# DLRM tower: selected-table intake moved into the first block, per-engine work schedules split by block kind, and a per-block copy of the selected ids

A Trainium2 kernel in raw Bass, reviewed for correctness before it was run.

## The reference

~~~python
import numpy as np
import jax
import jax.numpy as jnp
def _softmax(x, axis=-1):
    return jax.nn.softmax(x, axis=axis)
def _gelu(x):
    return jax.nn.gelu(x, approximate=True)
def _silu(x):
    return jax.nn.silu(x)
def _sigmoid(x):
    return jax.nn.sigmoid(x)
def _layernorm(x, axis=-1, eps=1e-05):
    m = jnp.mean(x, axis=axis, keepdims=True)
    v = jnp.var(x, axis=axis, keepdims=True)
    return (x - m) / jnp.sqrt(v + eps)
def _scatter_add(tgt, idx, src, axis=0):
    return tgt.at[idx].add(src)
def _segment_sum(src, seg, n):
    return jax.ops.segment_sum(src, seg, n)
kernel_name = 'mk_dlrm_tower_d1_rec_r8_64a30c'
def setup_inputs(seed: int=0):
    np.random.seed(seed)
    _w = jnp.asarray
    def _rec_inputs():
        import jax
        import jax.numpy as jnp
        _tk = jax.random.key(seed)
        ids = jnp.stack([jax.random.randint(jax.random.fold_in(_tk, 200 + f), (2048,), 0, v, jnp.int32) for f, v in enumerate([1000, 1250, 1000, 125000, 1250, 12500, 1000, 1000, 12500, 12500, 1250, 1250, 1000, 1000, 12500, 1250, 12500, 12500, 1000, 12500, 1000, 12500, 1000, 1000, 1000, 1000])], axis=1)
        tbl_0 = 0.05 * jax.random.normal(jax.random.fold_in(_tk, 500 + 0), (1000, 128), jnp.float32)
        tbl_1 = 0.05 * jax.random.normal(jax.random.fold_in(_tk, 500 + 1), (1250, 128), jnp.float32)
        tbl_2 = 0.05 * jax.random.normal(jax.random.fold_in(_tk, 500 + 2), (1000, 128), jnp.float32)
        tbl_3 = 0.05 * jax.random.normal(jax.random.fold_in(_tk, 500 + 3), (125000, 128), jnp.float32)
        tbl_4 = 0.05 * jax.random.normal(jax.random.fold_in(_tk, 500 + 4), (1250, 128), jnp.float32)
        tbl_5 = 0.05 * jax.random.normal(jax.random.fold_in(_tk, 500 + 5), (12500, 128), jnp.float32)
        tbl_6 = 0.05 * jax.random.normal(jax.random.fold_in(_tk, 500 + 6), (1000, 128), jnp.float32)
        tbl_7 = 0.05 * jax.random.normal(jax.random.fold_in(_tk, 500 + 7), (1000, 128), jnp.float32)
        tbl_8 = 0.05 * jax.random.normal(jax.random.fold_in(_tk, 500 + 8), (12500, 128), jnp.float32)
        tbl_9 = 0.05 * jax.random.normal(jax.random.fold_in(_tk, 500 + 9), (12500, 128), jnp.float32)
        tbl_10 = 0.05 * jax.random.normal(jax.random.fold_in(_tk, 500 + 10), (1250, 128), jnp.float32)
        tbl_11 = 0.05 * jax.random.normal(jax.random.fold_in(_tk, 500 + 11), (1250, 128), jnp.float32)
        tbl_12 = 0.05 * jax.random.normal(jax.random.fold_in(_tk, 500 + 12), (1000, 128), jnp.float32)
        tbl_13 = 0.05 * jax.random.normal(jax.random.fold_in(_tk, 500 + 13), (1000, 128), jnp.float32)
        tbl_14 = 0.05 * jax.random.normal(jax.random.fold_in(_tk, 500 + 14), (12500, 128), jnp.float32)
        tbl_15 = 0.05 * jax.random.normal(jax.random.fold_in(_tk, 500 + 15), (1250, 128), jnp.float32)
        tbl_16 = 0.05 * jax.random.normal(jax.random.fold_in(_tk, 500 + 16), (12500, 128), jnp.float32)
        tbl_17 = 0.05 * jax.random.normal(jax.random.fold_in(_tk, 500 + 17), (12500, 128), jnp.float32)
        tbl_18 = 0.05 * jax.random.normal(jax.random.fold_in(_tk, 500 + 18), (1000, 128), jnp.float32)
        tbl_19 = 0.05 * jax.random.normal(jax.random.fold_in(_tk, 500 + 19), (12500, 128), jnp.float32)
        tbl_20 = 0.05 * jax.random.normal(jax.random.fold_in(_tk, 500 + 20), (1000, 128), jnp.float32)
        tbl_21 = 0.05 * jax.random.normal(jax.random.fold_in(_tk, 500 + 21), (12500, 128), jnp.float32)
        tbl_22 = 0.05 * jax.random.normal(jax.random.fold_in(_tk, 500 + 22), (1000, 128), jnp.float32)
        tbl_23 = 0.05 * jax.random.normal(jax.random.fold_in(_tk, 500 + 23), (1000, 128), jnp.float32)
        tbl_24 = 0.05 * jax.random.normal(jax.random.fold_in(_tk, 500 + 24), (1000, 128), jnp.float32)
        tbl_25 = 0.05 * jax.random.normal(jax.random.fold_in(_tk, 500 + 25), (1000, 128), jnp.float32)
        _rk = jax.random.fold_in(_tk, 7)
        r_dense_features = -0.000520686 + 1.00062 * jax.random.normal(jax.random.fold_in(_rk, 101), (2048, 128), jnp.float32)
        W_top1 = 0.0405887 * jax.random.normal(jax.random.fold_in(_tk, 801), (607, 512), jnp.float32)
        W_top2 = 0.0441942 * jax.random.normal(jax.random.fold_in(_tk, 802), (512, 256), jnp.float32)
        W_top3 = 0.0625 * jax.random.normal(jax.random.fold_in(_tk, 803), (256, 1), jnp.float32)
        b_top1 = jnp.zeros((512,), jnp.float32)
        b_top2 = jnp.zeros((256,), jnp.float32)
        return (r_dense_features, ids, tbl_0, tbl_1, tbl_2, tbl_3, tbl_4, tbl_5, tbl_6, tbl_7, tbl_8, tbl_9, tbl_10, tbl_11, tbl_12, tbl_13, tbl_14, tbl_15, tbl_16, tbl_17, tbl_18, tbl_19, tbl_20, tbl_21, tbl_22, tbl_23, tbl_24, tbl_25, W_top1, b_top1, W_top2, b_top2, W_top3)
    r_dense_features, ids, tbl_0, tbl_1, tbl_2, tbl_3, tbl_4, tbl_5, tbl_6, tbl_7, tbl_8, tbl_9, tbl_10, tbl_11, tbl_12, tbl_13, tbl_14, tbl_15, tbl_16, tbl_17, tbl_18, tbl_19, tbl_20, tbl_21, tbl_22, tbl_23, tbl_24, tbl_25, W_top1, b_top1, W_top2, b_top2, W_top3 = _rec_inputs()
    def _L0_rec_setup():
        import jax, jax.numpy as jnp
        import numpy as np
        B, F, D = (2048, 26, 128)
        key = jax.random.key(seed)
        k1, k2 = jax.random.split(key)
        dense_features = jax.random.normal(k1, (B, D), dtype=jnp.float32)
        sparse_values = jax.random.normal(k2, (B, F, D), dtype=jnp.float32)
        return {'dense_features': dense_features, 'sparse_values': sparse_values}
    _L0_rec_all = _L0_rec_setup()
    _L0_rec_in = {k: v for k, v in _L0_rec_all.items() if k in ()}
    del _L0_rec_all
    return {'r_dense_features': r_dense_features, 'ids': ids, 'tbl_0': tbl_0, 'tbl_1': tbl_1, 'tbl_2': tbl_2, 'tbl_3': tbl_3, 'tbl_4': tbl_4, 'tbl_5': tbl_5, 'tbl_6': tbl_6, 'tbl_7': tbl_7, 'tbl_8': tbl_8, 'tbl_9': tbl_9, 'tbl_10': tbl_10, 'tbl_11': tbl_11, 'tbl_12': tbl_12, 'tbl_13': tbl_13, 'tbl_14': tbl_14, 'tbl_15': tbl_15, 'tbl_16': tbl_16, 'tbl_17': tbl_17, 'tbl_18': tbl_18, 'tbl_19': tbl_19, 'tbl_20': tbl_20, 'tbl_21': tbl_21, 'tbl_22': tbl_22, 'tbl_23': tbl_23, 'tbl_24': tbl_24, 'tbl_25': tbl_25, 'W_top1': W_top1, 'b_top1': b_top1, 'W_top2': W_top2, 'b_top2': b_top2, 'W_top3': W_top3}
def reference(r_dense_features, ids, tbl_0, tbl_1, tbl_2, tbl_3, tbl_4, tbl_5, tbl_6, tbl_7, tbl_8, tbl_9, tbl_10, tbl_11, tbl_12, tbl_13, tbl_14, tbl_15, tbl_16, tbl_17, tbl_18, tbl_19, tbl_20, tbl_21, tbl_22, tbl_23, tbl_24, tbl_25, W_top1, b_top1, W_top2, b_top2, W_top3):
    import jax
    import jax.numpy as jnp
    def _L0_rec_ref(dense_features, sparse_values):
        import jax, jax.numpy as jnp
        import numpy as np
        B, F, D = (2048, 26, 128)
        sd = jnp.einsum('bfd,bd->bf', sparse_values, dense_features)
        ss = jnp.einsum('bfd,bgd->bfg', sparse_values, sparse_values)
        iu, ju = jnp.triu_indices(F, k=1)
        pairs = ss[:, iu, ju]
        return jnp.concatenate([dense_features, sd, pairs], axis=1)
    e = jnp.stack([tbl_0[ids[:, 0]], tbl_1[ids[:, 1]], tbl_2[ids[:, 2]], tbl_3[ids[:, 3]], tbl_4[ids[:, 4]], tbl_5[ids[:, 5]], tbl_6[ids[:, 6]], tbl_7[ids[:, 7]], tbl_8[ids[:, 8]], tbl_9[ids[:, 9]], tbl_10[ids[:, 10]], tbl_11[ids[:, 11]], tbl_12[ids[:, 12]], tbl_13[ids[:, 13]], tbl_14[ids[:, 14]], tbl_15[ids[:, 15]], tbl_16[ids[:, 16]], tbl_17[ids[:, 17]], tbl_18[ids[:, 18]], tbl_19[ids[:, 19]], tbl_20[ids[:, 20]], tbl_21[ids[:, 21]], tbl_22[ids[:, 22]], tbl_23[ids[:, 23]], tbl_24[ids[:, 24]], tbl_25[ids[:, 25]]], axis=1)
    z = _L0_rec_ref(r_dense_features, e)
    z = z.reshape(z.shape[0], -1)
    h = jnp.concatenate([z, r_dense_features], axis=1)
    h = jnp.maximum(h @ W_top1 + b_top1, 0.0)
    h = jnp.maximum(h @ W_top2 + b_top2, 0.0)
    y = h @ W_top3
    return y
_drawn_inputs = setup_inputs
def setup_inputs(seed=0):
    import zlib
    import numpy as np
    out = dict(_drawn_inputs(seed))
    spreads = {'b_top1': (0.0, 0.1), 'b_top2': (0.0, 0.1)}
    factors = {}
    for name, (base, spread) in spreads.items():
        noise = np.random.default_rng([zlib.crc32(name.encode()), seed]).standard_normal(out[name].shape)
        drawn = base * np.exp(spread * noise) if base else spread * noise
        out[name] = jnp.asarray(drawn.astype(out[name].dtype))
    for name, factor in factors.items():
        out[name] = (out[name] * factor).astype(out[name].dtype)
    return out
~~~

## The kernel before

This version passed the check below.

~~~python
from contextlib import ExitStack
import numpy as np
import concourse.bass as bass
import concourse.mybir as mybir
ALU = mybir.AluOpType
ACT = mybir.ActivationFunctionType
F32 = mybir.dt.float32
F32R = mybir.dt.float32r
F16 = mybir.dt.float16
I32 = mybir.dt.int32
P = 128
TABLES = 26
FIELDS = TABLES + 1
SLOTS = 32
TILES_PER_BLOCK = 4
BLOCK = TILES_PER_BLOCK * P
QUAD = 4
GROUPS = P // QUAD
BATCH = 4
BATCHES = GROUPS // BATCH
COLS = FIELDS - 1
PAIRS = FIELDS * (FIELDS - 1) // 2
CHUNKS = 3
PC = PAIRS // CHUNKS
assert PC * CHUNKS == PAIRS and PC <= P
SELECTED = [7, 12, 13, 22, 23, 24, 25]
NS = len(SELECTED)
SELECTED_ROWS = 1000
CELLS = 8
CP = SELECTED_ROWS // CELLS
RING = 4
def in_runs(fields, longest):
    out = []
    for f in fields:
        if out and out[-1][-1] == f - 1 and len(out[-1]) < longest:
            out[-1].append(f)
        else:
            out.append([f])
    return out
LOTS = in_runs([t + 1 for t in range(TABLES) if t not in SELECTED], 4)
SELECTED_RUNS = in_runs([t + 1 for t in SELECTED], NS)
NL = len(LOTS)
WORK = {
    (0, 0): ("s", 0), (0, 2): ("s", 1), (0, 4): ("s", 2),
    (1, 0): ("r", 0), (1, 2): ("s", 3), (1, 4): ("r", 1),
    (2, 0): ("r", 2), (2, 1): ("s", 4), (2, 3): ("r", 3), (2, 4): ("s", 5),
    (3, 0): ("r", 4), (3, 1): ("s", 6), (3, 3): ("r", 5), (3, 4): ("r", 6),
}
def pair_runs():
    runs, at = [], 0
    for f in range(FIELDS - 1):
        g = f + 1
        while g < FIELDS:
            n = min(FIELDS - g, PC - at % PC)
            runs.append((f, g, n, at // PC, at % PC))
            at += n
            g += n
    assert at == PAIRS
    return runs
RUNS = pair_runs()
def dlrm_tower(nc, r_dense_features, ids, tables, W_top1, b_top1, W_top2, b_top2, W_top3, out):
    B = r_dense_features.shape[0]
    N1, N2 = W_top1.shape[1], W_top2.shape[1]
    TILES = B // P
    BLOCKS = TILES // TILES_PER_BLOCK
    C1, C2 = N1 // P, N2 // P
    assert B == BLOCKS * BLOCK and W_top1.shape[0] == 2 * P + PAIRS
    assert all(tables[t].shape[0] == SELECTED_ROWS == CP * CELLS for t in SELECTED)
    ids_v = ids.rearrange("(p t) f -> p t f", p=P)
    x_v = r_dense_features.rearrange("(p t) d -> p (t d)", p=P)
    out_v = out.rearrange("(p t) o -> p (t o)", p=P)
    gram_dram = nc.dram_tensor("gram_dram", [P, COLS * P], F32, kind="Internal").ap()
    gram_by_field = gram_dram.rearrange("(i f) (g s) -> f g i s", i=QUAD, g=COLS)
    with ExitStack() as ctx:
        def sb(name, shape, dt=F32):
            return ctx.enter_context(nc.sbuf_tensor(name, shape, dt))
        def pb(name, shape):
            return ctx.enter_context(nc.psum_tensor(name, shape, F32))
        def sem(name):
            return ctx.enter_context(nc.semaphore(name))
        ids_all = sb("ids_all", [P, TILES, TABLES], I32)
        ids_now = sb("ids_now", [P, TILES_PER_BLOCK, TABLES], I32)
        ids_half = sb("ids_half", [P, NS, TILES], F16)
        row_int = sb("row_int", [P, CELLS], I32)
        row_of = sb("row_of", [P, CELLS])
        xT = sb("xT", [P, BLOCKS, BLOCK])
        rows = sb("rows", [P, 2, TABLES - NS, P])
        raw = sb("raw", [P, 2, CELLS * P])
        table_hi = sb("table_hi", [P, NS, CELLS, P], F32R)
        table_lo = sb("table_lo", [P, NS, CELLS, P], F32R)
        spread = sb("spread", [P, 2, BLOCK], F16)
        onehot = sb("onehot", [P, RING, BLOCK], F32R)
        chosen = sb("chosen", [P, 2, NS, BLOCK])
        eT = sb("eT", [P, 2, GROUPS, QUAD, SLOTS])
        gram = sb("gram", [P, COLS, TILES_PER_BLOCK, GROUPS])
        pairs = sb("pairs", [P, CHUNKS, QUAD, P])
        w1d = sb("w1d", [P, N1])
        w1p = sb("w1p", [P, CHUNKS, N1])
        w2 = sb("w2", [P, C1, N2])
        w3 = sb("w3", [P, C2])
        b1 = sb("b1", [P, C1])
        b2 = sb("b2", [P, C2])
        h1T = sb("h1T", [P, C1, BLOCK])
        h2T = sb("h2T", [P, C2, BLOCK])
        y_all = sb("y_all", [P, TILES])
        ident = sb("ident", [P, P])
        ident_half = sb("ident_half", [P, P], F16)
        x_rows = gram[:, :, :, :].rearrange("p g t q -> p (g t q)")[:, 0:TILES * P]
        w1x = h1T[:, 0:2, :]
        turned = [pb(f"turned{i}", [P, 4, P]) for i in range(2)]
        product = [pb(f"product{i}", [P, 512]) for i in range(2)]
        layer_ps = [pb(f"layer_ps{i}", [P, 512]) for i in range(2)]
        spread_ps = pb("spread_ps", [P, TILES_PER_BLOCK, P])
        chosen_ps = pb("chosen_ps", [P, 512])
        ids_in = sem("ids_in")
        x_in = sem("x_in")
        w_in = sem("w_in")
        raw_in = [sem(f"raw_in{i}") for i in range(2)]
        ident_clear = sem("ident_clear")
        ident_ready = sem("ident_ready")
        row_int_ready = sem("row_int_ready")
        row_of_ready = sem("row_of_ready")
        ident_half_ready = sem("ident_half_ready")
        ids_half_ready = sem("ids_half_ready")
        ids_copied = sem("ids_copied")
        table_hi_ready = sem("table_hi_ready")
        table_lo_ready = sem("table_lo_ready")
        landed = [[sem(f"landed{i}_{n}") for n in range(NL)] for i in range(2)]
        lots_turned = sem("lots_turned")
        pads_clear = sem("pads_clear")
        w1d_ready = sem("w1d_ready")
        xT_filled = [sem("xT_filled_dve"), sem("xT_filled_act")]
        spread_ready = sem("spread_ready")
        spread_out = sem("spread_out")
        onehots_made = sem("onehots_made")
        onehots_used = sem("onehots_used")
        chosen_out = sem("chosen_out")
        eT_filled = [sem("eT_filled_dve"), sem("eT_filled_act")]
        eT_rest = sem("eT_rest")
        products_ready = sem("products_ready")
        products_out = [sem("products_out_dve"), sem("products_out_act")]
        gram_stored = sem("gram_stored")
        gram_free = sem("gram_free")
        pairs_in = sem("pairs_in")
        layer_ready = sem("layer_ready")
        layer_out = [sem("layer_out_dve"), sem("layer_out_act")]
        out_done = sem("out_done")
        pool_passed = sem("pool_passed")
        sp_passed = sem("sp_passed")
        LOTS_PER_BLOCK = NL * TILES_PER_BLOCK
        BATCHES_PER_BLOCK = BATCHES * TILES_PER_BLOCK
        CELLS_PER_BLOCK = NS * CELLS
        LAYERS = C1 + C2 + 1
        DVE_LAYERS, ACT_LAYERS = (LAYERS + 1) // 2, LAYERS // 2
        WEIGHTS = 7
        assert LOTS_PER_BLOCK % 2 == 0
        row_slot = {f: n for n, f in enumerate(f for lot in LOTS for f in lot)}
        def wait(eng, semaphore, b, per_block, more):
            if isinstance(b, int) and per_block * b + more <= 0:
                return
            eng.wait_ge(semaphore, b * per_block + more)
        def lots_of(j, who):
            return [n for n in range(NL) if (NL * j + n) % 2 == who]
        def by_member(samples):
            return samples.rearrange("p (i t q) -> p i t q", i=QUAD, q=GROUPS)
        def all_blocks(eng, steps):
            steps(0, False, True)
            with eng.Fori(1, BLOCKS - 1) as b:
                steps(b, True, True)
            steps(BLOCKS - 1, True, False)
        block = ctx.enter_context(nc.Block())
        @block.sync
        def _(sp):
            sp.dma_start(ids_all[:, :, :], ids_v).then_inc(ids_in, 16)
            sp.dma_start(x_rows, x_v).then_inc(x_in, 16)
            for k, t in enumerate(SELECTED):
                if k >= 2:
                    sp.wait_ge(table_hi_ready, k - 1)
                    sp.wait_ge(table_lo_ready, k - 1)
                sp.dma_start(raw[0:CP, k % 2, :], tables[t].rearrange("(p c) d -> p (c d)", p=CP))\
                  .then_inc(raw_in[k % 2], 16)
            sp.dma_start(w1x[:, 0, :], W_top1[0:P, :]).then_inc(w_in, 16)
            sp.dma_start(w1x[:, 1, :], W_top1[P + PAIRS:2 * P + PAIRS, :]).then_inc(w_in, 16)
            sp.dma_start(w1p[0:PC, :, :], W_top1[P:P + PAIRS, :].rearrange("(c p) n -> p c n", p=PC))\
              .then_inc(w_in, 16)
            sp.dma_start(w2[:, :, :], W_top2.rearrange("(c p) n -> p c n", p=P)).then_inc(w_in, 16)
            sp.dma_start(w3[:, :], W_top3.rearrange("(c p) o -> p (c o)", p=P),
                         allow_slow_non_contiguous=True).then_inc(w_in, 16)
            sp.dma_start(b1[:, :], b_top1.rearrange("(c p) -> p c", p=P),
                         allow_slow_non_contiguous=True).then_inc(w_in, 16)
            sp.dma_start(b2[:, :], b_top2.rearrange("(c p) -> p c", p=P),
                         allow_slow_non_contiguous=True).then_inc(w_in, 16)
            def steps(b, before, after):
                if before:
                    wait(sp, layer_ready, b, LAYERS, C1 + 1 - LAYERS)
                    sp.sem_inc(sp_passed, 1)
                for who in range(2):
                    wait(sp, products_out[who], b, BATCHES_PER_BLOCK, BATCHES_PER_BLOCK)
                sp.sem_inc(sp_passed, 1)
                sp.dma_start(gram_dram, gram[:, :, :, :].rearrange("p g t q -> p (g t q)"))\
                  .then_inc(gram_stored, 16)
                wait(sp, gram_stored, b, 16, 16)
                sp.sem_inc(gram_free, 1)
                for f, g, n, c, row in RUNS:
                    sp.dma_start(pairs[row:row + n, c, :, :], gram_by_field[f, g - 1:g - 1 + n, :, :])\
                      .then_inc(pairs_in, 16)
            all_blocks(sp, steps)
            sp.wait_ge(layer_out[0], BLOCKS * DVE_LAYERS + 1)
            sp.dma_start(out_v, y_all[:, :]).then_inc(out_done, 16)
            sp.wait_ge(out_done, 16)
        @block.gpsimd
        def _(pool):
            nc.gpsimd.memset(ident[:, :], 0.0).then_inc(ident_clear, 1)
            pool.wait_ge(ident_clear, 1)
            nc.gpsimd.affine_select(out=ident[:, :], in_=ident[:, :], compare_op=ALU.not_equal, fill=1.0,
                                    base=0, pattern=[[-1, P]], channel_multiplier=1).then_inc(ident_ready, 1)
            nc.gpsimd.iota(row_int[:, :], pattern=[[1, CELLS]], base=0, channel_multiplier=CELLS)\
              .then_inc(row_int_ready, 1)
            pool.wait_ge(ids_in, 16)
            def steps(b, before, after):
                for j in range(TILES_PER_BLOCK):
                    wait(pool, lots_turned, b, LOTS_PER_BLOCK, BLOCKS + NL * (j - 3))
                    nc.gpsimd.tensor_copy(ids_now[:, j, :], ids_all[:, bass.ds(b * TILES_PER_BLOCK + j, 1), :])\
                      .then_inc(ids_copied, 1)
                    for n, lot in enumerate(LOTS):
                        if n == 0:
                            wait(pool, ids_copied, b, TILES_PER_BLOCK, j + 1)
                        wait(pool, lots_turned, b, LOTS_PER_BLOCK, BLOCKS + NL * (j - 2) + n + 1)
                        pool.sem_inc(pool_passed, 1)
                        for f in lot:
                            nc.gpsimd.indirect_dma_start(
                                out=rows[:, j % 2, row_slot[f], :], out_offset=None, in_=tables[f - 1],
                                in_offset=bass.IndirectOffsetOnAxis(ap=ids_now[:, j, f - 1:f], axis=0),
                            ).then_inc(landed[j % 2][n], 16)
            steps(0, False, True)
            with pool.Fori(1, BLOCKS) as b:
                steps(b, True, True)
        def copy_lot(eng, copy, who, b, j, n):
            if n == lots_of(j, who)[0]:
                wait(eng, products_ready, b, BATCHES_PER_BLOCK, BATCHES * (j - 1))
            f0, k = LOTS[n][0], len(LOTS[n])
            wait(eng, lots_turned, b, LOTS_PER_BLOCK, BLOCKS + NL * j + n + 1)
            copy(eT[:, j % 2, :, :, f0:f0 + k].rearrange("p q i f -> p i q f"),
                 turned[who][:, 0:k, :].rearrange("p f (i q) -> p i q f", i=QUAD)).then_inc(eT_filled[who], 1)
        def copy_products(eng, copy, who, b, j):
            if j == 0 and not (isinstance(b, int) and b == 0):
                wait(eng, gram_free, b, 1, 0)
            for m in range(BATCHES):
                wait(eng, products_ready, b, BATCHES_PER_BLOCK, j * BATCHES + m + 1)
                for i in (2 * who, 2 * who + 1):
                    part = slice(SLOTS * i, SLOTS * (i + 1))
                    src = product[m % 2][part, 0:BATCH * QUAD * COLS]\
                        .rearrange("p (k i g) -> p k i g", k=BATCH, i=QUAD)[:, :, i, :]
                    dst = gram[part, :, j, m * BATCH:(m + 1) * BATCH].rearrange("p g k -> p k g")
                    last = copy(dst, src)
                last.then_inc(products_out[who], 1)
        def result_of(c):
            if c < C1:
                return by_member(h1T[:, c, :]), b1[:, c:c + 1]
            return h2T[:, c - C1, :].rearrange("p (t i q) -> p i t q", i=QUAD, q=GROUPS), b2[:, c - C1:c - C1 + 1]
        @block.vector
        def _(dve):
            nc.vector.memset(eT[:, :, :, :, FIELDS:SLOTS].rearrange("p t q i f -> p (t q i) f"), 0.0)\
              .then_inc(pads_clear, 1)
            dve.wait_ge(row_int_ready, 1)
            nc.vector.tensor_copy(row_of[:, :], row_int[:, :]).then_inc(row_of_ready, 1)
            dve.wait_ge(ident_ready, 1)
            nc.vector.tensor_copy(ident_half[:, :], ident[:, :]).then_inc(ident_half_ready, 1)
            dve.wait_ge(ids_in, 16)
            for k, t in enumerate(SELECTED):
                nc.vector.tensor_copy(ids_half[:, k, :], ids_all[:, :, t]).then_inc(ids_half_ready, 1)
            dve.wait_ge(row_of_ready, 1)
            for k in range(0, BLOCKS, 2):
                dve.wait_ge(lots_turned, k + 1)
                nc.vector.tensor_copy(xT[:, k, :].rearrange("p (i t q) -> p t i q", i=QUAD, q=GROUPS),
                                      turned[0][:, :, :].rearrange("p t (i q) -> p t i q", i=QUAD))\
                  .then_inc(xT_filled[0], 1)
            for who in range(2):
                dve.wait_ge(xT_filled[who], BLOCKS // 2)
            def make_onehots(b, k, cells):
                for c in cells:
                    if c == 0:
                        wait(dve, spread_out, b, NS, k + 1)
                    wait(dve, onehots_used, b, CELLS_PER_BLOCK, k * CELLS + c + 1 - RING)
                    nc.vector.tensor_scalar(onehot[:, c % RING, :], spread[:, k % 2, :], row_of[:, c:c + 1], None,
                                            ALU.is_equal).then_inc(onehots_made, 1)
            def select(b, k):
                make_onehots(b, k, range(RING, CELLS))
                if k + 1 < NS:
                    make_onehots(b, k + 1, range(RING))
            for k in range(NS):
                dve.wait_ge(table_hi_ready, k + 1)
                nc.vector.tensor_tensor(table_lo[0:CP, k, :, :].rearrange("p c d -> p (c d)"), raw[0:CP, k % 2, :],
                                        table_hi[0:CP, k, :, :].rearrange("p c d -> p (c d)").bitcast(F32),
                                        ALU.subtract).then_inc(table_lo_ready, 1)
                if k == 0:
                    make_onehots(0, 0, range(RING))
                select(0, k)
            dve.wait_ge(w_in, 16 * WEIGHTS)
            nc.vector.tensor_tensor(w1d[:, :], w1x[:, 0, :], w1x[:, 1, :], ALU.add).then_inc(w1d_ready, 1)
            dve.wait_ge(w1d_ready, 1)
            def steps(b, before, after):
                if after:
                    make_onehots(b + 1, 0, range(RING))
                for j in range(TILES_PER_BLOCK):
                    for n in range(NL):
                        if n in lots_of(j, 0):
                            copy_lot(dve, nc.vector.tensor_copy, 0, b, j, n)
                        if n == 0:
                            wait(dve, products_ready, b, BATCHES_PER_BLOCK, BATCHES * (j - 1))
                            if j == 0:
                                wait(dve, chosen_out, b, NS, NS)
                            nc.vector.tensor_copy(
                                eT[:, j % 2, :, :, 0].rearrange("p q i -> p i q"),
                                xT[:, bass.ds(b, 1), :].rearrange("p o (i t q) -> p (o t) i q", i=QUAD, q=GROUPS)[:, j, :, :],
                            )
                            k = 0
                            for run in SELECTED_RUNS:
                                for f in run:
                                    last = nc.vector.tensor_copy(
                                        eT[:, j % 2, :, :, f].rearrange("p q i -> p i q"),
                                        chosen[:, bass.ds(b % 2, 1), k, j * P:(j + 1) * P]
                                        .rearrange("p o (i q) -> p (o i) q", i=QUAD))
                                    k += 1
                            last.then_inc(eT_rest, 1)
                        kind, c = WORK.get((j, n), (None, 0))
                        if kind == "s" and after:
                            select(b + 1, c)
                        if kind == "r" and before and c % 2 == 0:
                            result(b - 1, c)
                    copy_products(dve, nc.vector.tensor_copy, 0, b, j)
            def result(b, c):
                wait(dve, layer_ready, b, LAYERS, c + 2)
                if c < C1 + C2:
                    dst, bias = result_of(c)
                    nc.vector.tensor_scalar(dst, by_member(layer_ps[0][:, :]), bias, 0.0, ALU.add, ALU.max)\
                      .then_inc(layer_out[0], 1)
                else:
                    nc.vector.tensor_copy(y_all[:, bass.ds(b * TILES_PER_BLOCK, TILES_PER_BLOCK)],
                                          layer_ps[0][:, 0:TILES_PER_BLOCK]).then_inc(layer_out[0], 1)
            all_blocks(dve, steps)
            for c in range(0, LAYERS, 2):
                result(BLOCKS - 1, c)
        @block.scalar
        def _(act):
            for k in range(1, BLOCKS, 2):
                act.wait_ge(lots_turned, k + 1)
                nc.scalar.copy(xT[:, k, :].rearrange("p (i t q) -> p t i q", i=QUAD, q=GROUPS),
                               turned[1][:, :, :].rearrange("p t (i q) -> p t i q", i=QUAD))\
                  .then_inc(xT_filled[1], 1)
            def copy_spread(b, k):
                wait(act, spread_ready, b, NS, k + 1)
                wait(act, onehots_made, b, CELLS_PER_BLOCK, (k - 1) * CELLS)
                nc.scalar.copy(spread[:, k % 2, :], spread_ps[:, :, :].rearrange("p t s -> p (t s)"))\
                  .then_inc(spread_out, 1)
            def copy_chosen(b, k):
                wait(act, onehots_used, b, CELLS_PER_BLOCK, (k + 1) * CELLS)
                if k == 0:
                    wait(act, eT_rest, b, TILES_PER_BLOCK, -TILES_PER_BLOCK)
                nc.scalar.copy(chosen[:, bass.ds(b % 2, 1), k, :].rearrange("p o s -> p (o s)"),
                               chosen_ps[:, :]).then_inc(chosen_out, 1)
            def select(b, k):
                if k + 1 < NS:
                    copy_spread(b, k + 1)
                copy_chosen(b, k)
            def split(k):
                act.wait_ge(raw_in[k % 2], 16 * (k // 2 + 1))
                nc.scalar.copy(table_hi[0:CP, k, :, :].rearrange("p c d -> p (c d)"), raw[0:CP, k % 2, :])\
                  .then_inc(table_hi_ready, 1)
            copy_spread(0, 0)
            split(0)
            for k in range(NS):
                if k + 1 < NS:
                    split(k + 1)
                select(0, k)
            act.wait_ge(w_in, 16 * WEIGHTS)
            def result(b, c):
                wait(act, layer_ready, b, LAYERS, c + 2)
                dst, bias = result_of(c)
                nc.scalar.activation(dst, by_member(layer_ps[1][:, :]), ACT.Relu, bias=bias)\
                  .then_inc(layer_out[1], 1)
            def steps(b, before, after):
                if after:
                    copy_spread(b + 1, 0)
                for j in range(TILES_PER_BLOCK):
                    for n in range(NL):
                        if n in lots_of(j, 1):
                            copy_lot(act, nc.scalar.copy, 1, b, j, n)
                        kind, c = WORK.get((j, n), (None, 0))
                        if kind == "s" and after:
                            select(b + 1, c)
                        if kind == "r" and before and c % 2 == 1:
                            result(b - 1, c)
                    copy_products(act, nc.scalar.copy, 1, b, j)
            all_blocks(act, steps)
            for c in range(1, LAYERS, 2):
                result(BLOCKS - 1, c)
        @block.tensor
        def _(pe):
            for who in range(2):
                pe.sem_inc(layer_out[who], 1)
            pe.sem_inc(layer_ready, 1)
            pe.wait_ge(ident_ready, 1)
            pe.wait_ge(x_in, 16)
            for k in range(BLOCKS):
                if k >= 2:
                    pe.wait_ge(xT_filled[k % 2], k // 2)
                for t in range(TILES_PER_BLOCK):
                    T = k * TILES_PER_BLOCK + t
                    last = nc.tensor.transpose(turned[k % 2][:, t, :], x_rows[:, T * P:(T + 1) * P], ident[:, :])
                last.then_inc(lots_turned, 1)
            for who in range(2):
                pe.wait_ge(xT_filled[who], BLOCKS // 2)
            def spread_ids(b, k):
                wait(pe, spread_out, b, NS, k)
                for t in range(TILES_PER_BLOCK):
                    column = ids_half[:, k, bass.ds(b * TILES_PER_BLOCK + t, 1)]
                    last = nc.tensor.matmul(spread_ps[:, t, :], column.broadcast_to([P, P]), ident_half[:, :],
                                            start=True, stop=True)
                last.then_inc(spread_ready, 1)
            def select(b, k):
                if k + 1 < NS:
                    spread_ids(b, k + 1)
                wait(pe, chosen_out, b, NS, k)
                for c in range(CELLS):
                    wait(pe, onehots_made, b, CELLS_PER_BLOCK, k * CELLS + c + 1)
                    for part in (table_hi, table_lo):
                        last = nc.tensor.matmul(chosen_ps[:, :], part[0:CP, k, c, :], onehot[0:CP, c % RING, :],
                                                start=(c == 0 and part is table_hi),
                                                stop=(c == CELLS - 1 and part is table_lo))
                    last.then_inc(onehots_used, 1)
            def transpose_lot(b, j, n):
                lot = LOTS[n]
                wait(pe, landed[j % 2][n], b, 32 * len(lot), 16 * len(lot) * (j // 2 + 1))
                who, before = (NL * j + n) % 2, (NL * j + n) // 2
                wait(pe, eT_filled[who], b, LOTS_PER_BLOCK // 2, before)
                for k, f in enumerate(lot):
                    last = nc.tensor.transpose(turned[who][:, k, :], rows[:, j % 2, row_slot[f], :], ident[:, :])
                last.then_inc(lots_turned, 1)
            def multiply(b, j):
                for who in range(2):
                    wait(pe, eT_filled[who], b, LOTS_PER_BLOCK // 2, sum(len(lots_of(t, who)) for t in range(j + 1)))
                wait(pe, eT_rest, b, TILES_PER_BLOCK, j + 1)
                for m in range(BATCHES):
                    for who in range(2):
                        wait(pe, products_out[who], b, BATCHES_PER_BLOCK, j * BATCHES + m - 1)
                    for k in range(BATCH):
                        q = m * BATCH + k
                        last = nc.tensor.matmul(product[m % 2][:, k * QUAD * COLS:(k + 1) * QUAD * COLS],
                                                eT[:, j % 2, q, :, :].rearrange("p i f -> p (i f)"),
                                                eT[:, j % 2, q, :, 1:FIELDS], start=True, stop=True)
                    last.then_inc(products_ready, 1)
            def result(b, c):
                done = {0: DVE_LAYERS, 1: ACT_LAYERS}
                if c < C1:
                    wait(pe, layer_out[c % 2], b, done[c % 2], c // 2 + 1)
                    units = slice(c * P, (c + 1) * P)
                    nc.tensor.matmul(layer_ps[c % 2][:, :], w1d[:, units],
                                     xT[:, bass.ds(b, 1), :].rearrange("p o s -> p (o s)"), start=True, stop=False)
                    if c == 0:
                        wait(pe, pairs_in, b, 16 * len(RUNS), 16 * len(RUNS))
                    for k in range(CHUNKS):
                        last = nc.tensor.matmul(layer_ps[c % 2][:, :], w1p[0:PC, k, units],
                                                pairs[0:PC, k, :, :].rearrange("p i s -> p (i s)"),
                                                start=False, stop=(k == CHUNKS - 1))
                elif c < C1 + C2:
                    for who in range(2):
                        most = C1 // 2 if who != c % 2 else c // 2
                        wait(pe, layer_out[who], b, done[who], most + 1)
                    for k in range(C1):
                        last = nc.tensor.matmul(layer_ps[c % 2][:, :], w2[:, k, (c - C1) * P:(c - C1 + 1) * P],
                                                h1T[:, k, :], start=(k == 0), stop=(k == C1 - 1))
                else:
                    for who in range(2):
                        wait(pe, layer_out[who], b, done[who], (C1 + C2) // 2 + 1)
                    for t in range(TILES_PER_BLOCK):
                        for k in range(C2):
                            last = nc.tensor.matmul(layer_ps[0][:, t:t + 1], h2T[:, k, t * P:(t + 1) * P],
                                                    w3[:, k:k + 1], start=(k == 0), stop=(k == C2 - 1))
                last.then_inc(layer_ready, 1)
            pe.wait_ge(ident_half_ready, 1)
            pe.wait_ge(ids_half_ready, NS)
            spread_ids(0, 0)
            for k in range(NS):
                pe.wait_ge(table_hi_ready, k + 1)
                pe.wait_ge(table_lo_ready, k + 1)
                select(0, k)
            pe.wait_ge(pads_clear, 1)
            pe.wait_ge(w_in, 16 * WEIGHTS)
            pe.wait_ge(w1d_ready, 1)
            def steps(b, before, after):
                if after:
                    spread_ids(b + 1, 0)
                for j in range(TILES_PER_BLOCK):
                    for n in range(NL):
                        transpose_lot(b, j, n)
                        kind, c = WORK.get((j, n), (None, 0))
                        if kind == "s" and after:
                            select(b + 1, c)
                        if kind == "r" and before:
                            result(b - 1, c)
                    multiply(b, j)
            all_blocks(pe, steps)
            for c in range(LAYERS):
                result(BLOCKS - 1, c)
    return nc
def kernel(**inputs):
    import concourse.bacc as bacc
    from concourse.bass_utils import run_bass_kernel_spmd
    names = ["r_dense_features", "ids"] + [f"tbl_{t}" for t in range(TABLES)] + \
            ["W_top1", "b_top1", "W_top2", "b_top2", "W_top3"]
    nc = bacc.Bacc("TRN2", target_bir_lowering=False, num_devices=1)
    arrays, aps = {}, {}
    for name in names:
        a = np.ascontiguousarray(inputs[name])
        arrays[f"in_{name}"] = a
        aps[name] = nc.dram_tensor(f"in_{name}", a.shape, mybir.dt.from_np(a.dtype), kind="ExternalInput").ap()
    out = nc.dram_tensor("out_y", [inputs["ids"].shape[0], 1], F32, kind="ExternalOutput").ap()
    dlrm_tower(nc, aps["r_dense_features"], aps["ids"], [aps[f"tbl_{t}"] for t in range(TABLES)],
               aps["W_top1"], aps["b_top1"], aps["W_top2"], aps["b_top2"], aps["W_top3"], out)
    return run_bass_kernel_spmd(nc, [arrays], core_ids=[0]).results[0]["out_y"]
~~~

## The change

The start of the kernel took in all seven selected tables before any block work began. The change spreads that intake over tile 0 of the first block, between the lot transposes, with separate schedules `FIRST`, `BETWEEN` and `LAST` that PE, DVE and ACT follow. Waits for the weights and for `w1d` move later, so their loads hide behind block 0. The ids that PE spreads now come from `ids_block`, a small buffer that DVE refills once per block, so the stationary operand has a fixed address.

~~~diff
--- before.py
+++ after.py
@@ -39,14 +39,19 @@
     return out
 LOTS = in_runs([t + 1 for t in range(TABLES) if t not in SELECTED], 4)
 SELECTED_RUNS = in_runs([t + 1 for t in SELECTED], NS)
 NL = len(LOTS)
-WORK = {
-    (0, 0): ("s", 0), (0, 2): ("s", 1), (0, 4): ("s", 2),
-    (1, 0): ("r", 0), (1, 2): ("s", 3), (1, 4): ("r", 1),
-    (2, 0): ("r", 2), (2, 1): ("s", 4), (2, 3): ("r", 3), (2, 4): ("s", 5),
-    (3, 0): ("r", 4), (3, 1): ("s", 6), (3, 3): ("r", 5), (3, 4): ("r", 6),
-}
+FIRST, BETWEEN, LAST = (
+    {(0, 0): [("t", 0)], (0, 1): [("t", 1)], (0, 2): [("t", 2), ("t", 3)], (0, 3): [("t", 4)],
+     (0, 4): [("t", 5), ("t", 6)], (1, 0): [("p", 0)], (1, 1): [("s", 0)], (1, 3): [("s", 1)],
+     (2, 0): [("s", 2)], (2, 2): [("s", 3)], (2, 4): [("s", 4)], (3, 0): [("s", 5)], (3, 2): [("s", 6)]},
+    {(0, 0): [("p", 0)], (0, 1): [("s", 0)], (0, 3): [("s", 1)], (0, 4): [("s", 2)],
+     (1, 0): [("r", 0)], (1, 2): [("s", 3)], (1, 4): [("r", 1)],
+     (2, 0): [("r", 2)], (2, 1): [("s", 4)], (2, 3): [("r", 3)], (2, 4): [("s", 5)],
+     (3, 0): [("r", 4)], (3, 1): [("s", 6)], (3, 3): [("r", 5)], (3, 4): [("r", 6)]},
+    {(1, 0): [("r", 0)], (1, 3): [("r", 1)], (2, 0): [("r", 2)], (2, 3): [("r", 3)],
+     (3, 0): [("r", 4)], (3, 2): [("r", 5)], (3, 3): [("r", 6)]},
+)
 def pair_runs():
     runs, at = [], 0
     for f in range(FIELDS - 1):
         g = f + 1
@@ -80,8 +85,9 @@
             return ctx.enter_context(nc.semaphore(name))
         ids_all = sb("ids_all", [P, TILES, TABLES], I32)
         ids_now = sb("ids_now", [P, TILES_PER_BLOCK, TABLES], I32)
         ids_half = sb("ids_half", [P, NS, TILES], F16)
+        ids_block = sb("ids_block", [P, NS, TILES_PER_BLOCK], F16)
         row_int = sb("row_int", [P, CELLS], I32)
         row_of = sb("row_of", [P, CELLS])
         xT = sb("xT", [P, BLOCKS, BLOCK])
         rows = sb("rows", [P, 2, TABLES - NS, P])
@@ -121,8 +127,9 @@
         row_int_ready = sem("row_int_ready")
         row_of_ready = sem("row_of_ready")
         ident_half_ready = sem("ident_half_ready")
         ids_half_ready = sem("ids_half_ready")
+        ids_block_ready = sem("ids_block_ready")
         ids_copied = sem("ids_copied")
         table_hi_ready = sem("table_hi_ready")
         table_lo_ready = sem("table_lo_ready")
         landed = [[sem(f"landed{i}_{n}") for n in range(NL)] for i in range(2)]
@@ -163,12 +170,12 @@
             return [n for n in range(NL) if (NL * j + n) % 2 == who]
         def by_member(samples):
             return samples.rearrange("p (i t q) -> p i t q", i=QUAD, q=GROUPS)
         def all_blocks(eng, steps):
-            steps(0, False, True)
+            steps(0, FIRST)
             with eng.Fori(1, BLOCKS - 1) as b:
-                steps(b, True, True)
-            steps(BLOCKS - 1, True, False)
+                steps(b, BETWEEN)
+            steps(BLOCKS - 1, LAST)
         block = ctx.enter_context(nc.Block())
         @block.sync
         def _(sp):
             sp.dma_start(ids_all[:, :, :], ids_v).then_inc(ids_in, 16)
@@ -189,10 +196,10 @@
             sp.dma_start(b1[:, :], b_top1.rearrange("(c p) -> p c", p=P),
                          allow_slow_non_contiguous=True).then_inc(w_in, 16)
             sp.dma_start(b2[:, :], b_top2.rearrange("(c p) -> p c", p=P),
                          allow_slow_non_contiguous=True).then_inc(w_in, 16)
-            def steps(b, before, after):
-                if before:
+            def steps(b, work):
+                if work is not FIRST:
                     wait(sp, layer_ready, b, LAYERS, C1 + 1 - LAYERS)
                     sp.sem_inc(sp_passed, 1)
                 for who in range(2):
                     wait(sp, products_out[who], b, BATCHES_PER_BLOCK, BATCHES_PER_BLOCK)
@@ -216,9 +223,9 @@
                                     base=0, pattern=[[-1, P]], channel_multiplier=1).then_inc(ident_ready, 1)
             nc.gpsimd.iota(row_int[:, :], pattern=[[1, CELLS]], base=0, channel_multiplier=CELLS)\
               .then_inc(row_int_ready, 1)
             pool.wait_ge(ids_in, 16)
-            def steps(b, before, after):
+            def steps(b):
                 for j in range(TILES_PER_BLOCK):
                     wait(pool, lots_turned, b, LOTS_PER_BLOCK, BLOCKS + NL * (j - 3))
                     nc.gpsimd.tensor_copy(ids_now[:, j, :], ids_all[:, bass.ds(b * TILES_PER_BLOCK + j, 1), :])\
                       .then_inc(ids_copied, 1)
@@ -231,11 +238,11 @@
                             nc.gpsimd.indirect_dma_start(
                                 out=rows[:, j % 2, row_slot[f], :], out_offset=None, in_=tables[f - 1],
                                 in_offset=bass.IndirectOffsetOnAxis(ap=ids_now[:, j, f - 1:f], axis=0),
                             ).then_inc(landed[j % 2][n], 16)
-            steps(0, False, True)
+            steps(0)
             with pool.Fori(1, BLOCKS) as b:
-                steps(b, True, True)
+                steps(b)
         def copy_lot(eng, copy, who, b, j, n):
             if n == lots_of(j, who)[0]:
                 wait(eng, products_ready, b, BATCHES_PER_BLOCK, BATCHES * (j - 1))
             f0, k = LOTS[n][0], len(LOTS[n])
@@ -287,48 +294,56 @@
             def select(b, k):
                 make_onehots(b, k, range(RING, CELLS))
                 if k + 1 < NS:
                     make_onehots(b, k + 1, range(RING))
-            for k in range(NS):
+            def take_in(k):
                 dve.wait_ge(table_hi_ready, k + 1)
                 nc.vector.tensor_tensor(table_lo[0:CP, k, :, :].rearrange("p c d -> p (c d)"), raw[0:CP, k % 2, :],
                                         table_hi[0:CP, k, :, :].rearrange("p c d -> p (c d)").bitcast(F32),
                                         ALU.subtract).then_inc(table_lo_ready, 1)
-                if k == 0:
-                    make_onehots(0, 0, range(RING))
                 select(0, k)
-            dve.wait_ge(w_in, 16 * WEIGHTS)
-            nc.vector.tensor_tensor(w1d[:, :], w1x[:, 0, :], w1x[:, 1, :], ALU.add).then_inc(w1d_ready, 1)
-            dve.wait_ge(w1d_ready, 1)
-            def steps(b, before, after):
-                if after:
-                    make_onehots(b + 1, 0, range(RING))
+            def take_ids(b):
+                nc.vector.tensor_copy(ids_block[:, :, :],
+                                      ids_half[:, :, bass.ds(b * TILES_PER_BLOCK, TILES_PER_BLOCK)])\
+                  .then_inc(ids_block_ready, 1)
+            def prepare(b):
+                take_ids(b)
+                make_onehots(b, 0, range(RING))
+            dve.wait_ge(ids_half_ready, NS)
+            prepare(0)
+            def fill_rest(b, j):
+                wait(dve, products_ready, b, BATCHES_PER_BLOCK, BATCHES * (j - 1))
+                if j == 0:
+                    wait(dve, chosen_out, b, NS, NS)
+                nc.vector.tensor_copy(
+                    eT[:, j % 2, :, :, 0].rearrange("p q i -> p i q"),
+                    xT[:, bass.ds(b, 1), :].rearrange("p o (i t q) -> p (o t) i q", i=QUAD, q=GROUPS)[:, j, :, :])
+                for k, f in enumerate(f for run in SELECTED_RUNS for f in run):
+                    last = nc.vector.tensor_copy(
+                        eT[:, j % 2, :, :, f].rearrange("p q i -> p i q"),
+                        chosen[:, bass.ds(b % 2, 1), k, j * P:(j + 1) * P].rearrange("p o (i q) -> p (o i) q", i=QUAD))
+                last.then_inc(eT_rest, 1)
+            def steps(b, work):
                 for j in range(TILES_PER_BLOCK):
                     for n in range(NL):
                         if n in lots_of(j, 0):
                             copy_lot(dve, nc.vector.tensor_copy, 0, b, j, n)
-                        if n == 0:
-                            wait(dve, products_ready, b, BATCHES_PER_BLOCK, BATCHES * (j - 1))
-                            if j == 0:
-                                wait(dve, chosen_out, b, NS, NS)
-                            nc.vector.tensor_copy(
-                                eT[:, j % 2, :, :, 0].rearrange("p q i -> p i q"),
-                                xT[:, bass.ds(b, 1), :].rearrange("p o (i t q) -> p (o t) i q", i=QUAD, q=GROUPS)[:, j, :, :],
-                            )
-                            k = 0
-                            for run in SELECTED_RUNS:
-                                for f in run:
-                                    last = nc.vector.tensor_copy(
-                                        eT[:, j % 2, :, :, f].rearrange("p q i -> p i q"),
-                                        chosen[:, bass.ds(b % 2, 1), k, j * P:(j + 1) * P]
-                                        .rearrange("p o (i q) -> p (o i) q", i=QUAD))
-                                    k += 1
-                            last.then_inc(eT_rest, 1)
-                        kind, c = WORK.get((j, n), (None, 0))
-                        if kind == "s" and after:
-                            select(b + 1, c)
-                        if kind == "r" and before and c % 2 == 0:
-                            result(b - 1, c)
+                        if n == 0 and (work is not FIRST or j > 0):
+                            fill_rest(b, j)
+                        for kind, c in work.get((j, n), []):
+                            if kind == "t":
+                                take_in(c)
+                            if kind == "p":
+                                prepare(b + 1)
+                            if kind == "s":
+                                select(b + 1, c)
+                            if kind == "r" and c % 2 == 0:
+                                result(b - 1, c)
+                    if work is FIRST and j == 0:
+                        fill_rest(b, j)
+                        dve.wait_ge(w_in, 16 * WEIGHTS)
+                        nc.vector.tensor_tensor(w1d[:, :], w1x[:, 0, :], w1x[:, 1, :], ALU.add)\
+                          .then_inc(w1d_ready, 1)
                     copy_products(dve, nc.vector.tensor_copy, 0, b, j)
             def result(b, c):
                 wait(dve, layer_ready, b, LAYERS, c + 2)
                 if c < C1 + C2:
@@ -368,31 +383,32 @@
                 nc.scalar.copy(table_hi[0:CP, k, :, :].rearrange("p c d -> p (c d)"), raw[0:CP, k % 2, :])\
                   .then_inc(table_hi_ready, 1)
             copy_spread(0, 0)
             split(0)
-            for k in range(NS):
-                if k + 1 < NS:
-                    split(k + 1)
-                select(0, k)
-            act.wait_ge(w_in, 16 * WEIGHTS)
             def result(b, c):
                 wait(act, layer_ready, b, LAYERS, c + 2)
                 dst, bias = result_of(c)
                 nc.scalar.activation(dst, by_member(layer_ps[1][:, :]), ACT.Relu, bias=bias)\
                   .then_inc(layer_out[1], 1)
-            def steps(b, before, after):
-                if after:
-                    copy_spread(b + 1, 0)
+            def steps(b, work):
                 for j in range(TILES_PER_BLOCK):
                     for n in range(NL):
                         if n in lots_of(j, 1):
                             copy_lot(act, nc.scalar.copy, 1, b, j, n)
-                        kind, c = WORK.get((j, n), (None, 0))
-                        if kind == "s" and after:
-                            select(b + 1, c)
-                        if kind == "r" and before and c % 2 == 1:
-                            result(b - 1, c)
+                        for kind, c in work.get((j, n), []):
+                            if kind == "t":
+                                if c + 1 < NS:
+                                    split(c + 1)
+                                select(0, c)
+                            if kind == "p":
+                                copy_spread(b + 1, 0)
+                            if kind == "s":
+                                select(b + 1, c)
+                            if kind == "r" and c % 2 == 1:
+                                result(b - 1, c)
                     copy_products(act, nc.scalar.copy, 1, b, j)
+                if work is FIRST:
+                    act.wait_ge(w_in, 16 * WEIGHTS)
             all_blocks(act, steps)
             for c in range(1, LAYERS, 2):
                 result(BLOCKS - 1, c)
         @block.tensor
@@ -412,10 +428,12 @@
             for who in range(2):
                 pe.wait_ge(xT_filled[who], BLOCKS // 2)
             def spread_ids(b, k):
                 wait(pe, spread_out, b, NS, k)
+                if k == 0:
+                    wait(pe, ids_block_ready, b, 1, 1)
                 for t in range(TILES_PER_BLOCK):
-                    column = ids_half[:, k, bass.ds(b * TILES_PER_BLOCK + t, 1)]
+                    column = ids_block[:, k, t:t + 1]
                     last = nc.tensor.matmul(spread_ps[:, t, :], column.broadcast_to([P, P]), ident_half[:, :],
                                             start=True, stop=True)
                 last.then_inc(spread_ready, 1)
             def select(b, k):
@@ -477,30 +495,32 @@
                         for k in range(C2):
                             last = nc.tensor.matmul(layer_ps[0][:, t:t + 1], h2T[:, k, t * P:(t + 1) * P],
                                                     w3[:, k:k + 1], start=(k == 0), stop=(k == C2 - 1))
                 last.then_inc(layer_ready, 1)
-            pe.wait_ge(ident_half_ready, 1)
-            pe.wait_ge(ids_half_ready, NS)
-            spread_ids(0, 0)
-            for k in range(NS):
+            def take_in(k):
                 pe.wait_ge(table_hi_ready, k + 1)
                 pe.wait_ge(table_lo_ready, k + 1)
                 select(0, k)
+            pe.wait_ge(ident_half_ready, 1)
             pe.wait_ge(pads_clear, 1)
-            pe.wait_ge(w_in, 16 * WEIGHTS)
-            pe.wait_ge(w1d_ready, 1)
-            def steps(b, before, after):
-                if after:
-                    spread_ids(b + 1, 0)
+            spread_ids(0, 0)
+            def steps(b, work):
                 for j in range(TILES_PER_BLOCK):
                     for n in range(NL):
                         transpose_lot(b, j, n)
-                        kind, c = WORK.get((j, n), (None, 0))
-                        if kind == "s" and after:
-                            select(b + 1, c)
-                        if kind == "r" and before:
-                            result(b - 1, c)
+                        for kind, c in work.get((j, n), []):
+                            if kind == "t":
+                                take_in(c)
+                            if kind == "p":
+                                spread_ids(b + 1, 0)
+                            if kind == "s":
+                                select(b + 1, c)
+                            if kind == "r":
+                                result(b - 1, c)
                     multiply(b, j)
+                if work is FIRST:
+                    pe.wait_ge(w_in, 16 * WEIGHTS)
+                    pe.wait_ge(w1d_ready, 1)
             all_blocks(pe, steps)
             for c in range(LAYERS):
                 result(BLOCKS - 1, c)
     return nc
~~~

## The check

The check is the build for the chip, then a run in the instruction-level simulator with its race detector on. The run must end, and the outputs must be finite and agree with the reference within bounds. The ways it can end:

A. it passes
B. a data race: two accesses to the same memory (SBUF, PSUM or DRAM) that nothing orders, a PSUM bank conflict among them
C. a semaphore race: a wait that different increments can meet, or an increment or clear that is not ordered with a wait and can change what the wait sees
D. deadlock or hang: instructions wait on each other for ever, whether the build finds the cycle, the simulator stops, or the run times out
E. NaN or inf turns up in an output or on the way
F. wrong values: finite, but they differ from the reference by more than the check allows
G. a read of memory that was never written or still holds another tile's data, or an access out of bounds
H. the build refuses the kernel: no space, an operand or instruction that the hardware rules do not allow, or a check of the builder such as low-precision accumulation
I. the chip stops the program with an error

## The review, before the run

Constants: `NL`=5, `BLOCKS`=4, `NS`=7, `CELLS`=8, `RING`=4. That gives 20 lots, 32 batches and 56 cells per block.

**`ids_block` (new, single buffer) deserves the least trust.** DVE writes it in `take_ids(b)`; PE reads it in `spread_ids(b, 0..6)`.
- RAW: `wait(pe, ids_block_ready, b, 1, 1)` at k=0 needs b+1. The increments are `prepare(0)`, `prepare(1)` in `FIRST`, and `prepare(b+1)` for b=1,2, four in all. The waits are 1, 2, 3, 4.
- WAR: before `take_ids(b+1)`, DVE has passed `wait(dve, spread_out, b, NS, k + 1)` for k=6, so `spread_out` is at least 7b+7. ACT raised that only after `spread_ready` 7b+7, which PE raised on the last matmul of `spread_ids(b, 6)`. DVE has also waited for `onehots_used` of at least 56b+52, which PE increments later still. Closed.
- Its source `ids_half` is guarded by the new `dve.wait_ge(ids_half_ready, NS)`.
- Index: `ids_block[:, k, t]` equals `ids_half[:, k, 4b+t]`, the old operand. Ids below 1000 are exact in F16.

**Intake interleaved with tile 0.** At `("t", c)`, ACT runs `split(c+1)` before `select(0, c)`.
- `split(c+1)` needs the raw load of table c+1, for which SP wants `table_hi_ready` and `table_lo_ready` at c. ACT has already passed `copy_chosen(0, c-1)`, so DVE is past the subtraction in `take_in(c-1)`. No cycle.
- DVE `take_in(c)` needs `table_hi_ready` at c+1, raised at slot c-1.
- PE starts cells 0..3 with one-hots made earlier; DVE makes 4..7 as `onehots_used` advances.
- On all three engines the lot transpose or copy precedes the work item at the same (j, n). `transpose_lot(0, 0, 2)` wants `eT_filled[0]`≥1, raised before t0.

**`fill_rest(0, 0)` moved to the end of tile 0.** It waits for `chosen_out`≥7, reached at t6. PE's `multiply(0, 0)` waits for `eT_rest`≥1, so fields 0 and the selected ones are written before use. Pads are covered by `pads_clear`. Tiles 1..3 and later blocks keep the n==0 position.

**Start-up.** PE `spread_ids(0, 0)` waits on `take_ids(0)`, which DVE issues before its first `spread_out` wait. No circular wait.

**`spread` slot 0 across blocks.** `copy_spread(b+1, 0)` only waits for `onehots_made`≥56(b+1)−8, yet k=6 of the previous block used the same slot. ACT's earlier `copy_chosen(b, 6)` waits for `onehots_used`≥56(b+1), which covers it in the new order too.

**`chosen`.** `copy_chosen(2, 0)` waits for `eT_rest`≥4 before reusing slot 0. For block 3 the bound is 8. Safe.

**`w1x` aliasing `h1T`.** DVE dropped its own `w1d_ready` wait. Its later write in `result` waits for `layer_ready`, which PE raises for a result only after waiting on `w1d_ready`. ACT's write of `h1T[:, 1, :]` follows the same chain. All readers of weights and biases wait for `w_in`=112 before block 1.

**Results in `LAST`.** Layer 4 needs results 0..3 from DVE and ACT, placed at (1,0) to (2,3). Result 6 at (3,3) needs ACT's result 5 at (3,2). The order is consistent.

**`gram`, `pairs`, `landed`.** SP and Pool logic is unchanged; `work is not FIRST` equals the old `before`. `x_rows` is read by PE before any product overwrites `gram`.

**PSUM.** Eight banks as before. `spread_ps` is guarded by `spread_out`, `chosen_ps` by `chosen_out`, and `turned` by `xT_filled`, then `eT_filled`.

**Space.** SBUF totals about 212,184 bytes per partition including the new 56. The Trainium skill's SBUF page gives about 208 KiB usable (212,992 bytes). It is tight but fits with 32- or 64-byte padding.

**Operands.** The DVE slice `bass.ds(b * TILES_PER_BLOCK, TILES_PER_BLOCK)` matches the [P,7,4] output. `ids_block[:, k, t:t+1]` keeps the [P,1] shape for the broadcast and is 2-byte aligned.

Chances: A 0.90, B 0.03, C 0.01, D 0.02, E 0.005, F 0.01, G 0.005, H 0.02, I 0.00.

Forecast: A

## The result

The version passed the check.

## Why

The run passed, so the build accepted the kernel, the run ended, the race detector stayed quiet and the values agreed. Which line closes which risk is read from the code; every slip below is not run.

**`ids_block`, one buffer for four blocks.** DVE refills it in `take_ids` and PE reads it in `spread_ids`.
- Read after write: `if k == 0: wait(pe, ids_block_ready, b, 1, 1)` asks for 1, 2, 3, 4. `prepare(0)`, the "p" of `FIRST` and the "p" of `BETWEEN` for b=1 and 2 supply exactly four increments.
- Write after read: before refilling, DVE has passed `wait(dve, spread_out, b, NS, k + 1)` at k=6, that is 7b+7. ACT gives that count only after `spread_ready`, which sits on PE's last matmul reading the buffer.
- Slip: place ("p", 0) before ("t", 6) in `FIRST`. DVE would wait in `make_onehots(1, 0, ...)` for `onehots_used` of 53. PE would stand at 48, waiting for `table_lo_ready` of 7, which DVE raises only later, in `take_in(6)`. Neither could move.

**`fill_rest(0, 0)`.** It needs `chosen_out` of 7, so all seven tables must be through. The guard `if n == 0 and (work is not FIRST or j > 0)` moves it behind the intake.
- PE's `multiply(0, 0)` still waits for `eT_rest` of 1, so it cannot read field 0 or the selected fields early.
- Slip: without the guard, `fill_rest(0, 0)` comes before `take_in(0)` in DVE's order. DVE would wait for ACT's `chosen_out`, ACT for PE's `spread_ready`, and PE for the first `table_lo_ready`, which DVE holds behind its own wait.

**Table intake over two `raw` slots.** SP reloads a slot after `table_hi_ready` and `table_lo_ready` reach k-1. ACT's `split(c+1)` therefore needs DVE's subtraction of table c-1. ACT has by then passed `copy_chosen(0, c-1)`, and PE could raise the `onehots_used` count for it only after `table_lo_ready` reached c. The supplier is always already past its step.

**Late weight waits.** SP issues the weights after the load of table 6, which waits for `table_hi_ready` of 5. ACT raises that in `split(4)`, inside ("t", 3). ACT's wait on `w_in` must therefore follow that split, and it stands at the end of `FIRST`.
- PE's wait on `w1d_ready` stands there too. Slip: left before `all_blocks`, PE would wait for `w1d_ready`. DVE raises it after `fill_rest(0, 0)`, which needs PE's selection. That is a deadlock.
- `w1x` lies in `h1T`. DVE no longer waits on `w1d_ready` itself, but its first `result` needs `layer_ready` of 2. PE gives that after `pe.wait_ge(w1d_ready, 1)`. ACT's first write into `h1T` hangs on the same chain.

**`spread` slot 0.** `copy_spread(b+1, 0)` waits only for 56(b+1)-8 one-hots, while k=6 of block b used the same slot. ACT's earlier `copy_chosen(b, 6)` waits for `onehots_used` of 56(b+1), so all reads are over. `FIRST` and `BETWEEN` put "p" after the previous group's last selection; `LAST` has no "p".

**Results.** `LAST` keeps the order 0 to 6 on PE, DVE and ACT, so every `layer_ready` and `layer_out` count still matches.

**Unsettled.** No run with a wait removed is shown, so the evidence does not say which waits are strictly needed. No timing is shown, so whether the intake hides behind block 0 is open.

## On a chip

No chip run is shown, and neither the timing nor the gain of the new schedule is measured. One unchanged dependence on the silicon is that DVE and ACT may read different partition halves of one `product` bank at the same time; the Trainium skill, page "PSUM — Partial Sum Buffer", reports accesses to different quadrants of one bank as clean on trn2. The other cross-engine orders traced above rest on semaphores in the code.

## The review in hindsight

The forecast was right. The deciding steps were the count for `ids_block` (increments four, waits 1 to 4, then `spread_out` of 7b+7 before the refill) and the walk through the intake, which traced the `raw` reloads and `table_hi_ready` to increments raised in earlier steps.

The review also saw that `copy_spread(b+1, 0)` waits for eight one-hots too few by its own line, and closed it with the earlier `copy_chosen(b, 6)` instead of calling it a race. It followed the dropped DVE wait on `w1d_ready` through PE to `layer_ready`, which is the chain that guards the `w1x` and `h1T` overlap.

One small gap is real: "It is tight but fits with 32- or 64-byte padding" takes the allocator's padding as known, though it is not in the kernel. The sum of 212,184 bytes checks out, and the build settled the rest. The review recorded the move of `fill_rest(0, 0)` as safe but did not say that leaving it in place would have deadlocked.

## What to carry to other kernels

When a start-up phase is folded into the first trip of a main loop, list every wait that stood between the two and ask whether its supplier, directly or through other engines, now lies behind that wait. Steps that need the whole phase finished must move behind it, as `fill_rest(0, 0)` and the `w1d_ready` wait did here.
For a new single buffer, count increments against waits over all trips, and find the later semaphore that proves the last read is over before the refill. A wait that looks too weak by its own numbers may be covered by an earlier wait on the same engine, so follow program order before calling it a race.
